# A change to a kernel

A Trainium2 kernel in raw Bass. Each change is traced through the code before it is run; then its result is given, and at the end why.

## The inputs

The reference program's inputs, by name, type and shape:

~~~text
x: float32 [4, 128, 64, 64]
L0_conv_g_w: float32 [64, 128]
L0_conv_g_b: float32 [64]
L0_conv_theta_w: float32 [64, 128]
L0_conv_theta_b: float32 [64]
L0_conv_phi_w: float32 [64, 128]
L0_conv_phi_b: float32 [64]
L0_conv_W_w: float32 [128, 64]
L0_conv_W_b: float32 [128]
L1_conv_Wq: float32 [128, 128]
L1_conv_bq: float32 [128]
L1_conv_Wk: float32 [128, 128]
L1_conv_bk: float32 [128]
L1_conv_Wv: float32 [128, 128]
L1_conv_bv: float32 [128]
~~~

## The kernel

This version passes the check below. Parts that the changes do not touch are left out, as marked.

~~~python
from contextlib import ExitStack
import concourse.bass as bass
from concourse import mybir
ALU = mybir.AluOpType
ACT = mybir.ActivationFunctionType
AX = mybir.AxisListType
F32 = mybir.dt.float32
F32R = mybir.dt.float32r
P = 128
QB = 512
KT = 128
TPG = 2
GC = TPG * QB
SUB = QB // P
P_BUFS = 8
SHARP_BUFS = 6
SLOTS_0 = (2, 3, 4, 5, 0, 1, 6, 7)
SHARED_BUFS = 2
HI_SLOTS = (2, 3, 4, 0, 1)
LO_BUFS = 3
LAG = 4
BATCH = 2
BATCH_AT = 1
PIECES_AT = [[3 if s in three else 2 if s < 14 else 0 for s in range(16)]
# ... lines 25 to 38 stand in the diff
K_LO_AT = 12
V_LO_AT = 13
COPIED = (0, 1)
class Stage:
    def __init__(self, t, layer, b, keys, prev=None, prev_nth=None, prev_b=None, prepares=None, made=None,
                 made_keys=None, prepared_before=None, nxt=None, opening=False, late_values=False):
        self.t, self.layer, self.b, self.keys = t, layer, b, keys
        self.prev, self.prev_nth, self.prev_b = prev, prev_nth, prev_b
        self.prepares, self.made, self.made_keys = prepares, made, made_keys
        self.prepared_before, self.nxt = prepared_before, nxt
        self.opening, self.late_values = opening, late_values
class Step:
    def __init__(self, stage, i, i_known, blocks, pieces_per_block):
        self.stage, self.layer, self.b, self.i, self.i_known = stage, stage.layer, stage.b, i, i_known
        self.parity = i_known % 2
        self.g = stage.t * blocks + i
        self.nth = self.b * blocks + i
        self.opens = i_known == 0
        self.prev = stage.prev if self.opens else self.layer
        self.prev_nth = stage.prev_nth if self.opens else self.nth - 1
        self.prev_b = stage.prev_b if self.opens else self.b
        self.prev_i = blocks - 1 if self.opens else i - 1
        last = i_known == blocks - 1
        self.nxt = self.layer if not last else stage.nxt[0] if stage.nxt else None
        self.nxt_b = self.b if not last else stage.nxt[1] if stage.nxt else None
# ... lines 64 to 69 stand in the diff
        self.next_q = None
        if i_known < blocks - 2:
            self.next_q = (self.layer, self.b, i + 2)
        elif stage.nxt:
            self.next_q = (stage.nxt[0], stage.nxt[1], i_known + 2 - blocks)
CONST_PARTS = (("wt_theta", P), ("wt_phi", P), ("wt_g", P // 2), ("wt_out", P), ("wt_q", P), ("wk", P),
               ("wt_v", P), ("idt", P), ("vec", 8), ("g_bias", 2))
def build(nc, x, consts, out):
    B, C, N = x.shape
    IC = P // 2
    assert C == P and 2 * IC == P and N % (2 * QB) == 0
    BLOCKS = N // QB
    TILES = N // KT
    GROUPS = TILES // TPG
    PIECES = SUB * BLOCKS
    assert all(GROUPS == len(a) and sum(a) == PIECES for a in PIECES_AT)
    assert BLOCKS == 8 and LAG == 4 and GROUPS == 2 * P_BUFS
    ADDS = GROUPS - 1
    TPC = QB // KT
    SCALES = (1.0, float(C) ** -0.5)
    X_PARTS = 4
    pieces = [(t, c) for c in range(BLOCKS) for t in range(SUB)]
    with ExitStack() as ctx:
        def sb(name, shape, dt=F32):
            return ctx.enter_context(nc.sbuf_tensor(name, shape, dt))
        def sem(name):
            return ctx.enter_context(nc.semaphore(name))
        mid = nc.dram_tensor("mid", [B, C, N], F32, kind="Internal").ap()
        scores = ctx.enter_context(nc.psum_tensor("scores", [P, 2, GC], F32))
        rough = ctx.enter_context(nc.psum_tensor("rough", [P, GC], F32))
        acc_out = ctx.enter_context(nc.psum_tensor("acc_out", [P, 2, QB], F32))
        query_max = rough[:, 0:SUB]
        keys_a = [sb(f"keys_a{n}", [P, N], F32R) for n in range(2)]
# ... lines 103 to 115 left out
        whole = sb("whole", [P, QB])
        probs_at = nc.sbuf_base
        probs = sb("probs", [P, P_BUFS, GC])
        sb("p_hi_tail", [P, len(HI_SLOTS) - SHARED_BUFS, GC], F32R)
        p_hi = nc.alloc_sbuf_tensor_at("p_hi", [P, len(HI_SLOTS), GC], F32R,
                                       offset=probs_at + (P_BUFS - SHARED_BUFS) * GC * 4)
        piece_max = sb("piece_max", [P, SUB, BLOCKS])
        sent_sums = sb("sent_sums", [P, 2, TPG, GC])
# ... lines 124 to 132 left out
        part, at = {}, 0
# ... lines 134 to 142 left out
        TH_B, PHI_B, OUT_B, Q_B, K_B, V_B, K_S = (vec[:, i:i + 1] for i in range(7))
# ... lines 144 to 156 left out
        p_phi, h_phi, l_phi = sem("p_phi"), sem("h_phi"), sem("l_phi")
# ... lines 158 to 161 left out
        s_p_lo = sem("s_p_lo")
# ... lines 163 to 171 left out
        s_whole = sem("s_whole")
        s_plus = sem("s_plus")
        s_used = sem("s_used")
# ... lines 175 to 177 left out
        s_sent = [[sem(f"s_sent_{m}_{n}") for n in range(TPG)] for m in range(2)]
# ... lines 179 to 189 left out
        def cols(t, i, n=QB):
            return t[:, bass.ds(i * n, n)] if not isinstance(i, int) else t[:, i * n:(i + 1) * n]
        def image(t, b):
            return t[b] if isinstance(b, int) else t[bass.ds(b, 1)].rearrange("a c n -> (a c) n")
        def settle(eng):
            eng.sem_inc(s_settled[eng], 1)
        def held(c):
            return cols((g_vals, hold)[c // 4], c % 4)
        def rd(ap):
            return ap.bitcast(F32)
# ... lines 200 to 204 left out
        def run_all(eng, block):
            last = BLOCKS - 1
            run_stage(eng, Stage(0, 0, 0, keys=0, prepares="phi", made=1, made_keys=1, nxt=(0, 1, 1), opening=True), block)
            run_stage(eng, Stage(1, 0, 1, keys=1, prev=0, prev_nth=last, prev_b=0, prepares="kv", made=0,
                                 made_keys=0, prepared_before="phi", nxt=(1, 0, 0)), block)
            for b in range(B - 2):
                run_stage(eng, Stage(2 * b + 2, 1, b, keys=0, prev=0, prev_nth=(b + 1) * BLOCKS + last, prev_b=b + 1,
                                     prepares="phi", made=b + 2, made_keys=1, prepared_before="kv",
                                     nxt=(0, b + 2, 1)), block)
                run_stage(eng, Stage(2 * b + 3, 0, b + 2, keys=1, prev=1, prev_nth=b * BLOCKS + last,
                                     prev_b=b, prepares="kv", made=b + 1, made_keys=0, prepared_before="phi",
                                     nxt=(1, b + 1, 0)), block)
            run_stage(eng, Stage(2 * B - 2, 1, B - 2, keys=0, prev=0, prev_nth=(B - 1) * BLOCKS + last, prev_b=B - 1,
                                 prepares="late", made=B - 1, made_keys=1, prepared_before="kv",
                                 nxt=(1, B - 1, 1)), block)
            run_stage(eng, Stage(2 * B - 1, 1, B - 1, keys=1, prev=1, prev_nth=(B - 2) * BLOCKS + last, prev_b=B - 2,
                                 late_values=True), block)
        def slot(st, s):
            return (st.groups_before + s) % SHARP_BUFS if st.layer else SLOTS_0[s % P_BUFS]
        def hi_slot(count):
            return HI_SLOTS[count % len(HI_SLOTS)]
        def hi_part(count):
            return p_hi[:, hi_slot(count)]
        def low_part(count):
            return p_lo[:, count % LO_BUFS]
        def used(g, s):
            return g * GROUPS + s + 1 + P_BUFS
        def added(nth, s):
            return nth * ADDS + max(s, 1) + P_BUFS
        def sent(nth, s):
            return 16 * (nth // 2 * (GROUPS - TPG) // TPG + s // TPG)
        def sent_sem(nth, s):
            return s_sent[nth % 2][s % TPG]
        def summed(eng, nth, s):
            if s in COPIED:
                eng.wait_ge(s_copied[s], 16 * nth + 16)
            else:
                eng.wait_ge(sent_sem(nth, s), sent(nth, s))
        def whole_of(g, s):
            return g * GROUPS + s + 3
        def probs_free_0(eng, st, s):
            if s >= P_BUFS:
                eng.wait_ge(s_used, used(st.g, s - P_BUFS))
                eng.wait_ge(s_plus, added(st.nth, s - P_BUFS))
            elif st.prev == 0:
                eng.wait_ge(s_used, used(st.g - 1, s + P_BUFS))
                eng.wait_ge(s_plus, added(st.prev_nth, s + P_BUFS))
            elif st.prev == 1 and s < SHARP_BUFS:
                eng.wait_ge(s_p_lo, halved(st.prev_nth, GROUPS - SHARP_BUFS + s))
                summed(eng, st.prev_nth, GROUPS - SHARP_BUFS + s)
            elif st.prev == 1:
                eng.wait_ge(s_used, used(st.g - 1, s + P_BUFS))
        def probs_free_1(eng, st, s):
            if s >= SHARP_BUFS or st.prev == 1:
                nth, last = st.nth, s - SHARP_BUFS
# ... lines 260 to 265 stand in the diff
                eng.wait_ge(s_used, used(st.g - 1, last))
                eng.wait_ge(s_plus, added(st.prev_nth, last))
        def shifted(nth, s):
            return nth * GROUPS + s + 1
        def fold(eng, layer, g, nth, parity):
            if layer == 0:
                eng.wait_ge(s_plus, added(nth, GROUPS - 1))
                halves = sums[:, 0:QB], sums[:, QB:GC]
            else:
                eng.wait_ge(sent_sem(nth, 0), sent(nth, GROUPS - 2))
                eng.wait_ge(sent_sem(nth, 1), sent(nth, GROUPS - 1))
                both = sent_sums[:, parity]
                eng.tensor_tensor(both[:, 0], both[:, 0], both[:, 1], ALU.add).then_inc(s_join, 1)
                eng.wait_ge(s_join, nth + 1)
                halves = both[:, 0, 0:QB], both[:, 0, QB:GC]
            eng.wait_ge(s_den, g + 1)
            eng.tensor_tensor(total[:], *halves, ALU.add).then_inc(s_fold, 1)
        def add(eng, st, s):
            if s == 0:
                return
            eng.wait_ge(s_whole, whole_of(st.g, s))
            if s == 1:
                if st.prev is not None:
                    eng.wait_ge(s_fold, st.g - (st.prev == 1))
                eng.tensor_tensor(sums, probs[:, slot(st, 0)], probs[:, slot(st, 1)], ALU.add).then_inc(s_plus, 1)
                return
            eng.wait_ge(s_plus, added(st.nth, s - 1))
            eng.tensor_tensor(sums, sums, probs[:, slot(st, s)], ALU.add).then_inc(s_plus, 1)
        def halved(nth, s):
            return nth * GROUPS + s + 1
        def before(st):
            return st.prev, st.g - 1, st.prev_nth, 1 - st.parity
        def two_banks(m):
            return cols(rough, m % 2)
        four_banks = (rough[:, 0:QB], rough[:, QB:GC], acc_out[:, 0], acc_out[:, 1])
        block = ctx.enter_context(nc.Block())
        @block.sync
        def _(sp):
            sp.dma_start(const_sb[:], consts).then_inc(s_const, 16)
            for k in range(X_PARTS):
                sp.dma_start(probs[:, k], cols(x[0], k, GC)).then_inc(s_x0[k], 16)
                if k == 0:
                    sp.dma_start(x_q[:], cols(image(x, 0), 0)).then_inc(s_xq, 16)
            def load_q(g, layer, b, i):
# ... lines 310 to 313 left out
                sp.dma_start(x_q[:], cols(image((x, mid)[layer], b), i)).then_inc(s_xq, 16)
            def load_residual(g, layer, b, i):
                sp.wait_ge(s_done, g + 2)
                settle(sp)
                sp.dma_start(x_res[:], cols(image((x, mid)[layer], b), i)).then_inc(s_xres, 16)
            def copy_probs(st, s):
                sp.wait_ge(s_whole, whole_of(st.g, s))
                if s == COPIED[0]:
                    sp.wait_ge(s_fold, st.g - (st.prev == 1))
                settle(sp)
                sp.dma_start(sent_sums[:, st.parity, s], probs[:, slot(st, s)]).then_inc(s_copied[s], 16)
            def store_mid(b, i):
                settle(sp)
                sp.dma_start(cols(image(mid, b), i), mid_new[:]).then_inc(s_mid, 16)
            def store_out(b, i):
                settle(sp)
                sp.dma_start(cols(image(out, b), i), result[:]).then_inc(s_stored, 16)
            def load_kv(st, layer, c):
                if layer == 1:
                    sp.wait_ge(s_mid, (st.stage.made * BLOCKS + c) * 16 + 48)
                settle(sp)
                sp.dma_start(x_kv[:], cols(image((x, mid)[layer], st.stage.made), c)).then_inc(s_xkv, 16)
# ... lines 336 to 341 left out
            def load_prep(st):
                kind, made = st.stage.prepares, st.stage.made
                if kind is None:
                    return
                if st.stage.opening:
                    if st.opens:
                        sp.wait_ge(l_phi, BLOCKS + 1)
                        load_kv(st, 0, 0)
                    elif st.i_known < BLOCKS - 1:
                        phi_read(BLOCKS + st.i + 1)
                        load_kv(st, 0, st.i + 1)
                else:
                    if not st.opens:
# ... lines 355 to 360 left out
            def block_program(st):
# ... lines 362 to 367 left out
                if st.prev is not None:
# ... lines 369 to 371 left out
                    else:
                        store_mid(st.prev_b, st.prev_i)
                load_residual(st.g, st.layer, st.b, st.i)
                if st.stage.opening and st.opens:
# ... lines 376 to 379 left out
            sp.wait_ge(s_done, 2 * B * BLOCKS + 2)
            store_out(B - 1, BLOCKS - 1)
            sp.wait_ge(s_stored, 16 * B * BLOCKS + 16)
            sp.wait_ge(s_mid, 16 * B * BLOCKS + 32)
        @block.tensor
        def _(pe):
            mm = nc.tensor.matmul
            def project(place, w, src, done):
                mm(place, w, src, start=True, stop=True).then_inc(done, 1)
            def project_keys(place, w, src, done):
                width = w.shape[1]
                for k in range(TPC):
                    last = mm(place[:, k * width:(k + 1) * width], src[:, k * KT:(k + 1) * KT], w,
                              start=True, stop=True)
                last.then_inc(done, 1)
            def next_queries(g, layer, place):
                pe.wait_ge(s_xq, 16 * g + 16)
                project(place, (wt_theta, wt_q)[layer], x_q[:], p_q)
            def rough_piece(keys, parity, piece, place):
                t, c = piece
                mm(place, qry_a[:, parity, t * P:(t + 1) * P], cols(keys, c), start=True, stop=True).then_inc(s_rough, 1)
            def shift_row(g, parity):
                pe.wait_ge(s_diag, g + 1)
                pe.wait_ge(s_done, g + 1)
                mm(acc_out[:, parity], ones_r[:], diag, start=True, stop=True).then_inc(s_row, 1)
            def score_group(st, s, between=None):
                if st.layer == 1 and s >= 2:
                    pe.wait_ge(s_shifted, shifted(st.nth, s - 2))
                elif s < 2 and st.prev == 1:
                    pe.wait_ge(s_shifted, shifted(st.prev_nth, GROUPS + s - 2))
                else:
                    pe.wait_ge(s_whole, whole_of(st.g, s - 2))
                hi, lo = keys_a[st.stage.keys], keys_b[st.stage.keys]
                g, parity = st.g, st.parity
                qa, qb = qry_a[:, parity], qry_b[:, parity]
                for h in range(TPG):
                    k = slice((s * TPG + h) * KT, (s * TPG + h + 1) * KT)
                    place = scores[:, s % 2, h * QB:(h + 1) * QB]
                    if h == 1 and between is not None:
                        between()
                    if st.layer == 0:
                        mm(place, hi[:, k], qa, start=True, stop=False)
                        if s == 0 and h == 0:
                            pe.wait_ge(s_row_sb, g + 1)
                        last = mm(place, lo[:, k], qb, start=False, stop=True)
                    else:
                        mm(place, hi[:, k], qa, start=True, stop=False)
                        mm(place, lo[:, k], qa, start=False, stop=False)
                        if s == 0 and h == 0:
# ... lines 429 to 439 stand in the diff
                for h in range(TPG):
                    k = slice((s % TPG * TPG + h) * KT, (s % TPG * TPG + h + 1) * KT)
                    hi, lo = v_hi[:, s // TPG, k], v_lo[:, s // TPG, k]
                    at = slice(h * QB, (h + 1) * QB)
                    tile = s * TPG + h
                    mm(acc_out[:, parity], hi, p_high[:, at], start=tile == 0, stop=False)
                    mm(acc_out[:, parity], hi, p_low[:, at], start=False, stop=False)
                    last = mm(acc_out[:, parity], lo, p_high[:, at], start=False, stop=tile == TILES - 1)
                last.then_inc(s_used, 1)
            def value_batch(vals, g, parity, first):
                if first == 0:
                    pe.wait_ge(s_done, g + 1)
                    pe.wait_ge(s_row_sb, g + 1)
                for s in range(first, first + BATCH):
                    pe.wait_ge(s_whole, whole_of(g, s))
                    for h in range(TPG):
                        p = probs[:, SLOTS_0[s % P_BUFS], h * QB:(h + 1) * QB]
                        last = mm(acc_out[h * IC:(h + 1) * IC, parity], cols(vals, s * TPG + h, IC), p,
# ... lines 458 to 471 stand in the diff
                pe.wait_ge(s_y, g + 1)
                pe.wait_ge(s_fold, g + 1)
                for t in range(SUB):
                    last = mm(acc_out[:, parity, 2 * t:2 * t + 2], total[:, t * P:(t + 1) * P], ones[:, 0:2],
                              start=True, stop=True)
                last.then_inc(s_den, 1)
            def reciprocal_rows(g, parity):
                pe.wait_ge(s_rdiag, 2 * g + 2)
                mm(acc_out[:, parity], ones_r[:], rdiag[:, 0], start=True, stop=False)
                mm(acc_out[:, parity], ones_r[:], rdiag[:, 1], start=False, stop=True).then_inc(s_rden, 1)
            def out_projection(g, parity):
                pe.wait_ge(s_norm, g + 1)
                mm(acc_out[:, parity], wt_out, o_sb[:], start=True, stop=True).then_inc(s_wy, 1)
            pe.wait_ge(s_const, 16)
            pe.wait_ge(s_set, 1)
            mm(rough[:, 0:2], wk, ones[:, 0:2], start=True, stop=True)
            mm(rough[:, QB:QB + 2], wt_out, g_bias, start=True, stop=True).then_inc(s_small, 1)
            pe.wait_ge(s_vec, 2)
            next_queries(0, 0, rough[:, 0:QB])
            def first_pieces(c):
                if c == 0:
                    pe.wait_ge(l_q, 1)
                pe.wait_ge(l_phi, c + 2)
                for m in range(c * SUB, (c + 1) * SUB):
                    if m >= SUB:
                        pe.wait_ge(s_reduced, m - SUB + 2)
                    rough_piece(keys_a[0], 0, pieces[m], four_banks[m % SUB])
            for c in range(BLOCKS):
                if c >= 2:
                    pe.wait_ge(h_phi, c - 1)
# ... lines 502 to 514 left out
            def block_program(st):
                at = PIECES_AT[st.layer]
                free_bank = acc_out[:, 1 - st.parity]
                stage = st.stage
                m = 0
                def piece():
                    nonlocal m
                    t, c = pieces[m]
                    if m == 0:
                        pe.wait_ge(h_q, st.g + 2)
                        if st.prev is None:
# ... lines 526 to 529 left out
                    if t == 0 and st.new_keys and st.nxt == 1:
                        pe.wait_ge(s_k_hi, st.nxt_b * BLOCKS + c + 1)
                    if t == 0 and st.new_keys and st.nxt == 0:
                        pe.wait_ge(l_phi, st.nxt_b * BLOCKS + c + 2)
                    pe.wait_ge(s_reduced, st.pieces + m)
                    rough_piece(keys_a[st.nxt_keys], 1 - st.parity, pieces[m], two_banks(m))
                    m += 1
                def project_phi(c, n):
                    pe.wait_ge(s_xkv, 16 * n + 16)
# ... lines 539 to 545 stand in the diff
                        pe.wait_ge(h_g, (st.b + 1) * BLOCKS)
                    if s == 0 and st.opens and st.layer == 1:
                        pe.wait_ge(l_k, (st.b + 1) * BLOCKS + 1)
                    pieces_first = st.layer == 0 and s > 0 and s % BATCH != BATCH_AT
                    if pieces_first:
                        for _ in range(min(at[s], 2)):
                            piece()
                    score_group(st, s, piece if st.layer == 1 and st.nxt is not None and at[s] == 3 else None)
                    if st.nxt is not None and not pieces_first:
                        for _ in range(min(at[s], 2)):
                            piece()
                    if s == ROW_AT and st.nxt is not None:
                        if stage.prepares == "kv":
                            pe.wait_ge(l_v, stage.made * BLOCKS + st.i + 1)
                        if stage.opening and st.i_known < BLOCKS - 1:
                            pe.wait_ge(h_g, BLOCKS + st.i + 2)
                        if stage.prepares == "phi" and not stage.opening:
                            pe.wait_ge(h_g, stage.made * BLOCKS + st.i + 1)
                        if stage.prepares == "late":
                            pe.wait_ge(h_hold, st.i + 1)
# ... lines 566 to 577 stand in the diff
                    if stage.opening and st.opens:
                        if s == OPEN_PHI_AT:
                            project_phi(0, 0)
                        if s == OPEN_G_AT:
                            project_g(0)
                    if stage.prepares == "phi" and not (stage.opening and st.new_keys):
                        c, n = (st.i + 1, st.i + 1) if stage.opening else (st.i, st.g)
                        if s == PHI_AT[st.prev or 0]:
                            project_phi(c, n)
                        if s == G_AT[st.prev or 0]:
                            project_g(c)
                    if s == V_AT and stage.prepares in ("kv", "late"):
                        pe.wait_ge(s_xkv, 16 * st.g + 16)
                        pe.wait_ge(s_done, st.g + 2)
                        project_keys(free_bank, wt_v, x_kv[:], p_v)
# ... lines 593 to 595 left out
                if st.ends:
                    for s in range(GROUPS - LAG, GROUPS):
                        halved_values(st.b, False, st.g, st.nth, st.parity, st.groups_before, s)
# ... lines 599 to 602 left out
        def _(act):
            def copy(dst, src, bias=None, scale=1.0):
                if bias is None:
                    return nc.scalar.activation(dst, src, ACT.Copy)
                return nc.scalar.activation(dst, src, ACT.Identity, bias=bias, scale=scale)
            def scaled(dst, src, scale):
                return nc.scalar.activation(dst, src, ACT.Copy, scale=scale)
# ... lines 610 to 618 stand in the diff
                act.wait_ge(p_g, n + 1)
                copy(cols(vals, c, TPC * IC), src[:, 0:TPC * IC]).then_inc(h_g, 1)
            def make_k(n, keys, c, src):
                act.wait_ge(l_k, n + 1)
                copy(cols(keys_a[keys], c), src, K_B, K_S).then_inc(s_k_hi, 1)
                copy(whole[:], src, K_B, K_S).then_inc(h_k, 1)
            def take_v(n, c, src):
                act.wait_ge(p_v, n + 1)
                copy(v_hi[:, c], src).then_inc(h_v, 1)
            def hold_v(n, c, src):
                act.wait_ge(p_v, n + 1)
                copy(held(c), src).then_inc(h_hold, 1)
            def move_v(g, c):
                act.wait_ge(s_used, used(g, TPG * c + 1))
                act.wait_ge(h_hold, c + 1)
                copy(v_hi[:, c], held(c)).then_inc(h_v, 1)
            def shift_to_row(layer, g, parity):
                act.wait_ge(s_row, g + 1)
                if layer == 0:
                    act.wait_ge(l_q, g + 1)
                    copy(qry_b[0:IC, parity], acc_out[0:IC, parity]).then_inc(s_row_sb, 1)
                else:
                    copy(shift_rows[:, parity], acc_out[:, parity]).then_inc(s_row_sb, 1)
            def reciprocal_diag(g, part):
                act.wait_ge(s_rparts, 2 * g + part + 1)
                for t in range(SUB):
                    last = scaled(rdiag[:, part, t * P:(t + 1) * P], idt, rd(rparts[:, part, t:t + 1]))
                last.then_inc(s_rdiag, 1)
            def take_output(g, parity):
                act.wait_ge(s_used, (g + 1) * GROUPS + P_BUFS)
                act.wait_ge(s_done, g + 2)
                copy(o_sb[:], acc_out[:, parity]).then_inc(s_y, 1)
            def probs_shifted(st, s):
                act.wait_ge(s_shifted, shifted(st.nth, s))
                place = probs[:, slot(st, s)]
                ahead = len(HI_SLOTS)
                act.wait_ge(s_used, used(st.g, s - ahead) if s >= ahead else used(st.g - 1, s + GROUPS - ahead))
                place_hi = hi_slot(st.groups_before + s)
# ... lines 657 to 663 stand in the diff
                probs_free_0(act, st, s)
                nc.scalar.activation(probs[:, slot(st, s)], scores[:, s % 2], ACT.Exp,
                                     scale=SCALES[0]).then_inc(s_whole, 1)
            act.wait_ge(s_const, 16)
            act.wait_ge(s_vec, 2)
            take_q_hi(0, 0, 0, rough[:, 0:QB])
            for c in range(BLOCKS):
                if c >= 2:
                    act.wait_ge(l_phi, c)
                take_phi(c, 0, c, scores[:, c % 2, 0:QB], (whole, x_kv)[c % 2])
# ... lines 674 to 676 left out
            def block_program(st):
                free_bank = acc_out[:, 1 - st.parity]
                stage = st.stage
                def prepare_phi(c, s, phi_at, g_at):
                    n = stage.made * BLOCKS + c
                    if s == phi_at + 1:
# ... lines 683 to 689 stand in the diff
                    if s == K_AT:
                        act.wait_ge(s_xkv, 16 * st.g + 16)
                        if st.opens and stage.prepares == "kv":
                            act.wait_ge(l_phi, (stage.made + 2) * BLOCKS + 1)
                        make_k(stage.made * BLOCKS + st.i, stage.made_keys, st.i, x_kv[:])
                for s in range(GROUPS):
                    if s == ROW_AT and st.nxt is not None:
                        shift_to_row(st.nxt, st.g + 1, 1 - st.parity)
                    if st.prev is not None and s == TAKE_AT[st.prev]:
                        layer, g, _, parity = before(st)
                        take_output(g, parity)
                    if s == GROUPS - 1 and st.next_q:
                        act.wait_ge(s_scores, (st.g + 1) * GROUPS)
                        take_q_hi(st.g + 2, st.next_q[0], st.parity, two_banks(1))
                    if st.layer == 0:
# ... lines 705 to 712 stand in the diff
                        prepare_phi(st.i + 1 if stage.opening else st.i, s, PHI_AT[st.prev or 0], G_AT[st.prev or 0])
                    if stage.prepares in ("kv", "late"):
                        prepare_k(s)
                    if s == V_AT + 1 and stage.prepares == "kv":
# ... lines 717 to 726 stand in the diff
                    reciprocal_diag(st.g, 1)
            run_all(act, block_program)
        @block.vector
        def _(dve):
            def reduce_piece(n, piece, src):
                t, c = piece
                dve.wait_ge(s_rough, n + 1)
                nc.vector.reduce_max(piece_max[:, t, c:c + 1], src, AX.X).then_inc(s_reduced, 1)
# ... lines 735 to 741 left out
                    query_max.unsqueeze(2).to_broadcast([P, SUB, P]), ALU.mult).then_inc(s_diag, 1)
            def shift_scores(st, s):
                dve.wait_ge(s_scores, st.g * GROUPS + s + 1)
                probs_free_1(dve, st, s)
                dve.wait_ge(s_row_sb, st.g + 1)
                nc.vector.tensor_tensor(
# ... lines 748 to 753 stand in the diff
            def split_q(g, layer, parity, src):
                dve.wait_ge(h_q, g + 1)
                nc.vector.scalar_tensor_tensor(out=qry_b[:, parity], in0=src, scalar=(TH_B, Q_B)[layer],
                                               in1=rd(qry_a[:, parity]), op0=ALU.add,
                                               op1=ALU.subtract).then_inc(l_q, 1)
            def reciprocals(g, parity):
                dve.wait_ge(s_den, g + 2)
                den = acc_out[:, parity, 0:2 * SUB].rearrange("p (t c) -> p t c", c=2)[:, :, 0:1]
                rcol = acc_out[:, parity, 2 * SUB:3 * SUB]
# ... lines 763 to 766 left out
                nc.vector.tensor_tensor(rparts[:, 1], rcol, rd(rparts[:, 0]), ALU.subtract).then_inc(s_rparts, 1)
            def normalise(layer, g, nth, parity):
                dve.wait_ge(s_rden, g + 1)
                if layer == 0:
                    nc.vector.tensor_tensor(o_sb[:], o_sb[:], acc_out[:, parity], ALU.mult).then_inc(s_norm, 1)
                else:
                    nc.vector.tensor_tensor(acc_out[:, parity], o_sb[:], acc_out[:, parity],
                                            ALU.mult).then_inc(s_norm, 1)
            def finish(layer, g, nth, parity):
                dve.wait_ge(s_xres, 16 * g + 16)
                if layer == 0:
                    dve.wait_ge(s_wy, nth + 1)
                    dve.wait_ge(s_mid, 16 * nth + 32)
                    src, dst, bias = acc_out[:, parity], mid_new[:], OUT_B
                else:
                    dve.wait_ge(s_norm, g + 1)
                    dve.wait_ge(s_stored, 16 * nth + 16)
                    src, dst, bias = acc_out[:, parity], result[:], V_B
                nc.vector.scalar_tensor_tensor(out=dst, in0=src, scalar=bias, in1=x_res[:],
                                               op0=ALU.add, op1=ALU.add).then_inc(s_done, 1)
            for free, n in ((s_reduced, 1), (s_whole, 2), (s_plus, P_BUFS),
                            (s_den, 1), (s_used, P_BUFS), (s_done, 2), (s_stored, 16),
                            (s_mid, 32), (l_phi, 1), (l_k, 1)):
                dve.sem_inc(free, n)
# ... lines 791 to 798 left out
            nc.vector.tensor_tensor(OUT_B, rough[:, QB:QB + 1], vec[:, 7:8], ALU.add).then_inc(s_vec, 1)
# ... lines 800 to 802 left out
                reduce_piece(m, piece, four_banks[m % SUB])
            shift(0)
            split_q(1, 0, 1, rough[:, 0:QB])
            def block_program(st):
                at = PIECES_AT[st.layer]
                m = 0
# ... lines 809 to 817 stand in the diff
                    if s == DIAG_AT and st.nxt is not None:
                        shift(st.g + 1)
                    if st.layer == 1 and st.nxt is not None and at[s] == 3:
                        reduce_piece(st.pieces + m, pieces[m], two_banks(m))
# ... lines 822 to 827 stand in the diff
                            m += 1
                    if st.layer == 0 and at[s] == 3:
                        reduce_piece(st.pieces + m, pieces[m], two_banks(m))
                        m += 1
                    if s == V_LO_AT and st.stage.prepares == "kv":
                        split_v(st.stage.made * BLOCKS + st.i, st.i, acc_out[:, 1 - st.parity])
                if st.next_q:
                    split_q(st.g + 2, st.next_q[0], st.parity, two_banks(1))
                if st.ends:
# ... lines 837 to 842 left out
        def _(pool):
            def lo_part(dst, w, hi, done):
                nc.gpsimd.tensor_tensor(dst, w, rd(hi), ALU.subtract).then_inc(done, 1)
            def split_phi(n, keys, c, buf):
                pool.wait_ge(h_phi, n + 1)
                at = cols(keys_a[keys], c)[0:IC]
                lo_part(at, buf[0:IC], at, l_phi)
            def split_k(n, keys, c):
                pool.wait_ge(h_k, n + 1)
                lo_part(cols(keys_b[keys], c), whole[:], cols(keys_a[keys], c), l_k)
            def split_held(n, c):
# ... lines 854 to 859 stand in the diff
                elif st.prev == 1:
                    pool.wait_ge(s_used, used(st.g - 1, s + GROUPS - LO_BUFS))
                lo_part(low_part(st.groups_before + s), probs[:, slot(st, s)], hi_part(st.groups_before + s), s_p_lo)
            def send(st, s):
                pool.wait_ge(s_whole, whole_of(st.g, s))
                summed(pool, st.nth, s - TPG)
                settle(pool)
                nc.gpsimd.dma_start(sent_sums[:, st.parity, s % TPG], probs[:, slot(st, s)],
                                    accum_op=ALU.add).then_inc(sent_sem(st.nth, s), 16)
            for n in range(2):
                nc.gpsimd.memset(keys_b[n][0:IC, :].bitcast(F32), 1.0 / IC).then_inc(s_ones, 1)
            for c in range(BLOCKS):
                split_phi(c, 0, c, (whole, x_kv)[c % 2])
# ... lines 873 to 881 stand in the diff
                    if st.layer == 0:
                        add(pool, st, s)
                    if st.layer == 1 and s >= GROUPS - TPG:
                        send(st, s)
                    if st.layer == 1:
                        split_probs(st, s)
                    if st.layer == 1 and s not in COPIED and s < GROUPS - TPG:
# ... lines 889 to 902 stand in the diff
    import numpy as np
    import concourse.bacc as bacc
    from concourse.bass_utils import run_bass_kernel_spmd
    def turned(w):
        return np.asarray(w).T
    def twice(a):
# ... lines 909 to 937 left out
~~~

## The check

Each version is built for the chip and then run in the instruction-level simulator with its race detector on. The run must end, and the outputs must be finite and agree with the reference within bounds. A version can fail by a data race, a semaphore race, a deadlock, NaN or inf, wrong values, a read of memory that it has not written, or a refusal by the build. The simulator fills memory that was never written with NaN and refuses most reads of bytes that still belong to an earlier tile.

## Change 1, to the kernel above

~~~diff
--- before.py
+++ after.py
@@ -25,14 +25,15 @@
              for three in ((6, 8, 10, 12), (7, 8, 10, 12))]
 TAKE_AT = (3, 4)
 FOLD_AT = {None: (None, None), 0: (1, 1), 1: (3, 2)}
-DEN_AT = 5
-RDEN_AT = 8
+DEN_AT = (5, 6)
+RDEN_AT = (8, 9)
 OUT_AT = 10
-FINISH_AT = (11, 9)
-PHI_AT, G_AT = (11, 9), (13, 12)
+FINISH_AT = (11, 10)
+PHI_AT, G_AT = (11, 10), (13, 13)
 OPEN_PHI_AT, OPEN_G_AT = 2, 4
 K_AT, V_AT = 11, 11
-MOVES_AT = ({6: 0, 9: 1, 12: 2}, {5: 3, 7: 4, 9: 5, 11: 6, 13: 7})
+MOVES_AT = {-1: {8: 0, 12: 1}, 0: {4: 2, 6: 3, 8: 4, 10: 5, 12: 6}, 1: {8: 7}}
+WHOLE_OPENING, WHOLE_ENDING = (14, 15), (5, 10)
 NEXT_Q_AT = 14
 DIAG_AT = 14
 ROW_AT = 15
@@ -64,6 +65,13 @@
         self.nxt_keys = stage.keys if not last else stage.nxt[2] if stage.nxt else None
         self.new_keys = last
         self.ends = self.nxt is None
+        self.whole_groups = WHOLE_OPENING if stage.late_values and self.opens else WHOLE_ENDING if self.ends else ()
+        self.moves = {}
+        if stage.late_values:
+            self.moves = MOVES_AT.get(i_known, {})
+        if stage.prepares == "late" and last:
+            self.moves = MOVES_AT[-1]
+        self.held_from = self.g - i_known - 1 if stage.late_values else self.g
         self.pieces = (self.g + 1) * pieces_per_block
         self.groups_before = 2 * blocks * (i_known + (blocks if stage.late_values else 0))
         self.prev_groups_before = 2 * blocks * (blocks - 1) if self.opens else self.groups_before - 2 * blocks
@@ -260,6 +268,10 @@
                 if last < 0:
                     nth, last = st.prev_nth, last + GROUPS
                 eng.wait_ge(s_p_lo, halved(nth, last))
+                if s >= SHARP_BUFS and last in st.whole_groups:
+                    eng.wait_ge(s_used, used(st.g, last))
+                if s < SHARP_BUFS and st.stage.late_values and st.i_known == 1 and last in WHOLE_OPENING:
+                    eng.wait_ge(s_used, used(st.g - 1, last))
                 summed(eng, nth, last)
             else:
                 last = P_BUFS + SLOTS_0.index(s)
@@ -429,11 +441,19 @@
                             pe.wait_ge(l_q, g + 1)
                         last = mm(place, hi[:, k], qb, start=False, stop=True)
                 last.then_inc(s_scores, 1)
-            def halved_values(b, first_block, g, nth, parity, groups_before, s):
+            def whole_values(g, parity, place, s):
+                pe.wait_ge(s_whole, whole_of(g, s))
+                vals = held(s // TPG)
+                for h in range(TPG):
+                    k = slice((s % TPG * TPG + h) * KT, (s % TPG * TPG + h + 1) * KT)
+                    last = mm(acc_out[:, parity], vals[:, k], probs[:, place, h * QB:(h + 1) * QB],
+                              start=False, stop=s == GROUPS - 1 and h == TPG - 1)
+                last.then_inc(s_used, 1)
+            def halved_values(b, first_blocks, g, nth, parity, groups_before, s):
                 if s == 0:
                     pe.wait_ge(s_done, g + 1)
                     pe.wait_ge(s_row_sb, g + 1)
-                if first_block:
+                if first_blocks:
                     pe.wait_ge(l_v, b * BLOCKS + s // TPG + 1)
                 pe.wait_ge(s_p_lo, halved(nth, s))
                 p_high, p_low = hi_part(groups_before + s), low_part(groups_before + s)
@@ -458,14 +478,19 @@
                                   start=s == 0, stop=s == GROUPS - 1)
                     last.then_inc(s_used, 1)
             def values(st, s):
-                if s < LAG and st.prev == 1:
-                    halved_values(st.prev_b, False, st.g - 1, st.prev_nth, 1 - st.parity, st.prev_groups_before,
-                                  GROUPS + s - LAG)
+                if s < LAG and st.prev == 1 and st.stage.late_values and st.i_known == 1 and GROUPS + s - LAG in WHOLE_OPENING:
+                    n = GROUPS + s - LAG
+                    whole_values(st.g - 1, 1 - st.parity, (st.prev_groups_before + n) % SHARP_BUFS, n)
+                elif s < LAG and st.prev == 1:
+                    halved_values(st.prev_b, st.stage.late_values and st.i_known == 1, st.g - 1, st.prev_nth,
+                                  1 - st.parity, st.prev_groups_before, GROUPS + s - LAG)
                 if s == BATCH_AT and st.prev == 0:
                     first = st.stage.opening or (st.opens and st.layer == 0)
                     value_batch(g_first if first else g_vals, st.g - 1, 1 - st.parity, GROUPS - BATCH)
-                if s >= LAG and st.layer == 1:
-                    halved_values(st.b, st.opens, st.g, st.nth, st.parity, st.groups_before, s - LAG)
+                if s >= LAG and st.layer == 1 and s - LAG in st.whole_groups:
+                    whole_values(st.g, st.parity, slot(st, s - LAG), s - LAG)
+                elif s >= LAG and st.layer == 1:
+                    halved_values(st.b, st.opens or (st.stage.late_values and st.i_known == 1), st.g, st.nth, st.parity, st.groups_before, s - LAG)
                 if s > BATCH and s % BATCH == BATCH_AT and st.layer == 0:
                     value_batch(g_first if st.stage.opening else g_vals, st.g, st.parity, s - BATCH - BATCH_AT)
             def denominators(g, parity):
@@ -539,7 +564,10 @@
                     pe.wait_ge(s_done, st.g + 2)
                     project(free_bank, wt_phi, x_kv[:], p_phi)
                 def project_g(c):
-                    pe.wait_ge(h_phi, stage.made * BLOCKS + c + 1)
+                    if st.layer == 1:
+                        pe.wait_ge(l_phi, stage.made * BLOCKS + c + 2)
+                    else:
+                        pe.wait_ge(h_phi, stage.made * BLOCKS + c + 1)
                     project_keys(free_bank, wt_g, x_kv[:], p_g)
                 for s in range(GROUPS):
                     if s == 0 and st.opens and st.layer == 0 and st.prev is not None:
@@ -566,12 +594,12 @@
                         shift_row(st.g + 1, 1 - st.parity)
                     if st.prev is not None:
                         layer, g, nth, parity = before(st)
-                        if s == DEN_AT:
+                        if s == DEN_AT[layer]:
                             denominators(g, parity)
                         if s == OUT_AT and layer == 0:
                             out_projection(g, parity)
                     values(st, s)
-                    if s == RDEN_AT and st.prev is not None:
+                    if st.prev is not None and s == RDEN_AT[st.prev]:
                         reciprocal_rows(st.g - 1, 1 - st.parity)
                     if st.layer == 0 and at[s] == 3:
                         piece()
@@ -610,9 +638,10 @@
             def take_q_hi(g, layer, parity, src):
                 act.wait_ge(p_q, g + 1)
                 copy(qry_a[:, parity], src, (TH_B, Q_B)[layer]).then_inc(h_q, 1)
-            def take_phi(n, keys, c, src, buf):
+            def take_phi(n, keys, c, src, buf=None):
                 act.wait_ge(p_phi, n + 1)
-                copy(buf[0:IC], src[0:IC], PHI_B[0:IC])
+                if buf is not None:
+                    copy(buf[0:IC], src[0:IC], PHI_B[0:IC])
                 copy(cols(keys_b[keys], c)[IC:P], src[IC:P], PHI_B[IC:P])
                 copy(cols(keys_a[keys], c), src, PHI_B).then_inc(h_phi, 1)
             def take_g(n, vals, c, src):
@@ -657,7 +686,8 @@
                 if st.prev == 0 and place_hi < SHARED_BUFS and s < ahead:
                     act.wait_ge(s_plus, added(st.prev_nth, GROUPS - SHARED_BUFS + place_hi))
                     act.wait_ge(s_used, used(st.g - 1, GROUPS - SHARED_BUFS + place_hi))
-                nc.scalar.activation(p_hi[:, place_hi], place, ACT.Exp, scale=SCALES[1])
+                if s not in st.whole_groups:
+                    nc.scalar.activation(p_hi[:, place_hi], place, ACT.Exp, scale=SCALES[1])
                 nc.scalar.activation(place, place, ACT.Exp, scale=SCALES[1]).then_inc(s_whole, 1)
             def probs_direct(st, s):
                 act.wait_ge(s_scores, st.g * GROUPS + s + 1)
@@ -683,7 +713,7 @@
                         act.wait_ge(l_phi, n + 1)
                         if st.opens and not stage.opening:
                             act.wait_ge(l_k, (stage.made - 1) * BLOCKS + 1)
-                        take_phi(n, stage.made_keys, c, free_bank, whole)
+                        take_phi(n, stage.made_keys, c, free_bank, whole if stage.layer == 0 else None)
                     if s == g_at + 1:
                         take_g(n, g_vals, c, free_bank)
                 def prepare_k(s):
@@ -705,8 +735,8 @@
                         probs_direct(st, s)
                     if st.layer == 1:
                         probs_shifted(st, s)
-                    if s in (DEN_AT + 1, DEN_AT + 2) and st.prev is not None:
-                        reciprocal_diag(st.g - 1, s - DEN_AT - 1)
+                    if st.prev is not None and s - DEN_AT[st.prev] in (1, 2):
+                        reciprocal_diag(st.g - 1, s - DEN_AT[st.prev] - 1)
                     if stage.opening and st.opens:
                         prepare_phi(0, s, OPEN_PHI_AT, OPEN_G_AT)
                     if stage.prepares == "phi" and not (stage.opening and st.new_keys):
@@ -717,10 +747,8 @@
                         take_v(stage.made * BLOCKS + st.i, st.i, free_bank)
                     if s == V_AT + 1 and stage.prepares == "late":
                         hold_v(stage.made * BLOCKS + st.i, st.i, free_bank)
-                    if stage.prepares == "late" and st.new_keys and s in MOVES_AT[0]:
-                        move_v(st.g, MOVES_AT[0][s])
-                    if stage.late_values and st.opens and s in MOVES_AT[1]:
-                        move_v(st.g - 1, MOVES_AT[1][s])
+                    if s in st.moves:
+                        move_v(st.held_from, st.moves[s])
                 if st.ends:
                     take_output(st.g, st.parity)
                     reciprocal_diag(st.g, 0)
@@ -748,6 +776,11 @@
                     probs[:, slot(st, s)].rearrange("p (h c) -> p h c", c=QB),
                     scores[:, s % 2].rearrange("p (h c) -> p h c", c=QB),
                     shift_rows[:, st.parity].unsqueeze(1).to_broadcast([P, TPG, QB]), ALU.add).then_inc(s_shifted, 1)
+            def split_phi(n, keys, c, src):
+                dve.wait_ge(h_phi, n + 1)
+                at = cols(keys_a[keys], c)[0:IC]
+                nc.vector.scalar_tensor_tensor(out=at, in0=src[0:IC], scalar=PHI_B[0:IC], in1=rd(at),
+                                               op0=ALU.add, op1=ALU.subtract).then_inc(l_phi, 1)
             def split_v(n, c, src):
                 dve.wait_ge(h_v, n + 1)
                 nc.vector.tensor_tensor(v_lo[:, c], src, rd(v_hi[:, c]), ALU.subtract).then_inc(l_v, 1)
@@ -809,9 +842,9 @@
                 for s in range(GROUPS):
                     if st.prev is not None:
                         layer, g, nth, parity = before(st)
-                        if s == DEN_AT + 1:
+                        if s == DEN_AT[layer] + 1:
                             reciprocals(g, parity)
-                        if s == RDEN_AT + 1:
+                        if s == RDEN_AT[layer] + 1:
                             normalise(layer, g, nth, parity)
                         if s == FINISH_AT[layer]:
                             finish(layer, g, nth, parity)
@@ -822,6 +855,8 @@
                         m += 1
                     if st.layer == 1:
                         shift_scores(st, s)
+                    if st.layer == 1 and st.stage.prepares == "phi" and s == PHI_AT[st.prev] + 2:
+                        split_phi(st.stage.made * BLOCKS + st.i, st.stage.made_keys, st.i, acc_out[:, 1 - st.parity])
                     if st.nxt is not None:
                         for _ in range(min(at[s], 2)):
                             reduce_piece(st.pieces + m, pieces[m], two_banks(m))
@@ -854,6 +889,9 @@
                 pool.wait_ge(h_v, n + 1)
                 lo_part(v_lo[:, c], held(c), v_hi[:, c], l_v)
             def split_probs(st, s):
+                if s in st.whole_groups:
+                    pool.sem_inc(s_p_lo, 1)
+                    return
                 pool.wait_ge(s_whole, whole_of(st.g, s))
                 if s >= LO_BUFS:
                     pool.wait_ge(s_used, used(st.g, s - LO_BUFS))
@@ -873,9 +911,6 @@
             def block_program(st):
                 stage = st.stage
                 for s in range(GROUPS):
-                    if stage.late_values and st.opens and s - 1 in MOVES_AT[1]:
-                        c = MOVES_AT[1][s - 1]
-                        split_held(st.b * BLOCKS + c, c)
                     if s == FOLD_AT[st.prev][st.layer]:
                         layer, g, nth, parity = before(st)
                         fold(pool, layer, g, nth, parity)
@@ -889,14 +924,13 @@
                         send(st, s)
                     if stage.opening and st.opens and s == OPEN_PHI_AT + 1:
                         split_phi(BLOCKS, stage.made_keys, 0, whole)
-                    if s == PHI_AT[st.prev or 0] + 1 and stage.prepares == "phi" and not (stage.opening and st.new_keys):
-                        c = st.i + 1 if stage.opening else st.i
-                        split_phi(stage.made * BLOCKS + c, stage.made_keys, c, whole)
+                    if stage.opening and s == PHI_AT[0] + 1 and not st.new_keys:
+                        split_phi(stage.made * BLOCKS + st.i + 1, stage.made_keys, st.i + 1, whole)
                     if s == K_LO_AT and stage.prepares in ("kv", "late"):
                         split_k(stage.made * BLOCKS + st.i, stage.made_keys, st.i)
-                    if stage.prepares == "late" and st.new_keys and s - 1 in MOVES_AT[0]:
-                        c = MOVES_AT[0][s - 1]
-                        split_held(stage.made * BLOCKS + c, c)
+                    if s - 1 in st.moves:
+                        c = st.moves[s - 1]
+                        split_held((stage.b if stage.late_values else stage.made) * BLOCKS + c, c)
             run_all(pool, block_program)
 def kernel(x, L0_conv_g_w, L0_conv_g_b, L0_conv_theta_w, L0_conv_theta_b, L0_conv_phi_w, L0_conv_phi_b,
            L0_conv_W_w, L0_conv_W_b, L1_conv_Wq, L1_conv_bq, L1_conv_Wk, L1_conv_bk, L1_conv_Wv, L1_conv_bv):
~~~

### Trace

1. Hunks in order.
 - Constants: DEN_AT, RDEN_AT, FINISH_AT, PHI_AT, G_AT are indexed by the previous layer. MOVES_AT is keyed by block (-1, 0, 1). WHOLE_OPENING is (14, 15) and WHOLE_ENDING is (5, 10).
 - Step: adds whole_groups, moves, held_from.
 - probs_free_1: adds s_used waits for whole groups.
 - PE: adds whole_values, which reads held() and probs. halved_values gets a wider l_v flag. project_g waits on l_phi in layer 1.
 - ACT: take_phi may skip `whole`. p_hi is not written for whole groups. Moves are rescheduled.
 - DVE: adds split_phi, reading acc_out's free bank and incrementing l_phi.
 - Pool: split_probs becomes `pool.sem_inc(s_p_lo, 1)` for whole groups. The layer 1 split_phi is gone. split_held is rescheduled.

2. Tail pipeline with prev == 1. PE consumes groups 12..15 at s=0..3 and ACT takes the output at 4. Denominators run at PE 6, reciprocals at DVE 7, diagonals at ACT 7 and 8, rows at PE 9, and normalise then finish at DVE 10. `if s == RDEN_AT[layer] + 1` stands before the finish line, so s_norm is issued first. project_phi at PE 10 waits `s_done, st.g + 2`, which finish supplies before shift_scores(10). With prev == 0 the numbers stay 5, 8, 11. No cycle appears.

3. Does DVE's split_phi collide with PE or ACT on the free bank? It waits h_phi n+1, incremented by ACT's last copy of that bank. project_g waits l_phi n+2. l_phi starts at 1 and gains one per chunk, so chunk n leaves n+2. For made=2, c=0, n=16: h_phi 17, l_phi 18. The accesses follow PE, ACT, DVE, PE, then ACT's take_g after p_g. The bank is kept apart.

4. Operand legality of that split: in0 is PSUM, the scalar PHI_B[0:IC] and in1 are SBUF, and the output is keys_a in place. Only one tensor input is in PSUM, and all start at partition 0. ACT's three copies complete in FIFO order before h_phi. Skipping `whole` leaves no reader, since the Pool split for layer 1 was removed too. l_phi now has splits on two engines incrementing it, but `prepare_phi` waits `l_phi, n + 1` before chunk n, so the Pool increments of the opening precede DVE's first split.

5. Deadlock around l_phi. Layer 1 piece counts accumulate to 27 after s=11. At s=12 PE does piece 27 (c=6) inside score_group, then piece 28 (c=7, t=0), which in the last block waits on l_phi for chunk 7. DVE at s=12 reduces 27, shifts group 12, whose scores are complete, then splits phi (10 + 2 = 12). ACT made h_phi at s=11. The wait is met. In the first block, prev == 0, the split is at DVE 13 and project_g at PE 13, after score_group(13). That is also met.

6. Moves. In the last "late" block, c=0 at s=8 needs used(g, 1), done at PE 5, and c=1 at s=12 needs group 3, done at PE 7. In late block 0, held_from = g-1: c=2..6 at s=4, 6, 8, 10, 12. c=6 needs used(g-1, 13), done at PE s=1. In block 1, held_from = g-2 and c=7 goes at s=8. Chunk 7's older readers are groups 14 and 15 of the late stage's last block; block 0 reads held(7) instead. h_v and l_v run B*8-8+c+1 in order.

7. Can PE wait for a split that waits for PE? Block 0, group 4 at PE 8 needs Pool's split after Pool s=5. split_probs(5) needs used 2, done at PE 6. Group 6 at PE 10 needs Pool 7, which needs used 4 from PE 8. Group 10 at PE 14 needs Pool 11, which needs used 8 from PE 12. Group 12 is consumed in block 1 at s=0, and Pool 13 needs used 10 from PE 14. Each is earlier.

8. Groups 14 and 15 of block 1 are read in block 2, where the l_v flag is False. Is chunk 7 ordered? split_held(7) is at Pool s=9, and split_probs(14) follows on Pool with its own s_p_lo increment, which PE awaits. The Trainium skill's GPSIMD page gives per-core FIFO and completion when all eight cores are done, so the later increment implies the earlier write. v_hi follows through h_v.

9. Whole values. held(7), held(2), held(5) were written by hold_v, and PE waited h_hold up to 8 at ROW_AT. No printed work in the final stage rewrites g_vals; hold's placement is left out. probs is awaited through s_whole. start is False, and group 0 started the bank. stop falls on group 15, h=1. The ending tail, 12..15, contains no whole group.

10. Slot reuse. Block 1, s=4 and 5 reuse the slots of groups 14 and 15, with waits used(g-1, 14) and used(g-1, 15), met at PE s=2 and 3. In the ending block s=11 reuses group 5's slot and waits used(g, 5), met at PE 9. Group 10's slot has no later user there. The p_hi and p_lo rings still advance by s_used, which whole_values increments.

11. Can `pool.sem_inc(s_p_lo, 1)` pass an unfinished split? In the ending block split_probs(4) is issued, then send(4), then the bare increment at s=5. The Trainium skill's PSUM page says a trailing sequencer increment is not a completion signal. s_p_lo could then read halved(nth, 4) before lo(4) lands. PE's wait for group 4 comes at s=8, after value group 3, and DVE's at s=10; timing separates them, no semaphore does. Whether sem_inc is treated as such an increment by the build and detector is not shown. send(4)'s DMA stands between but waits on other semaphores. This stays open as a possible semaphore race.

12. Weighing. Buffers, banks, counts and cycles close on printed waits. The only open item is step 11, possible rather than certain. The riskiest new access is otherwise the DVE read of the free bank, closed by `pe.wait_ge(l_phi, stage.made * BLOCKS + c + 2)`. The forecast is a pass, with a semaphore race as the main alternative.

Verdict before the run: it passes the check (chance of passing: 60 in 100).

### Result

The version failed with a semaphore race.

~~~text
SemaphoreRace: Pool (I-37157) increments semaphore 127:s_p_lo from 501 to 502 and is not ordered after PE (I-18302)'s wait for it >= 499, which can be met by Pool (I-37138) (incremented it to 499) and also by this update: on hardware the wait may pass after either.
~~~

## Trying a fix

Step 11 found this fault. With nth 31, 499 is group 2's count and 501 group 4's; 502 is group 5's bare `pool.sem_inc(s_p_lo, 1)`. Pool must first wait for its own preceding count. That placement also covers groups 10, 14 and 15.

~~~diff
--- before.py
+++ after.py
@@ -891,4 +891,5 @@
             def split_probs(st, s):
                 if s in st.whole_groups:
+                    pool.wait_ge(s_p_lo, halved(st.nth, s - 1))
                     pool.sem_inc(s_p_lo, 1)
                     return
~~~

Waiting for `halved(st.nth, s - 1)` puts the bare increment after every earlier one; for group 5 it waits for 501. The splits already issued supply that count, and group 15 takes it from group 14's increment, so no cycle is added. Counts and space stay as they were. The main risk is a hidden fault in the new readers of `held` or the free bank, since the placement of `hold` is not printed. Chance of passing: 83 in 100.

The patched version passed the check.

The pass confirms the cause, and the patch cures the fault in the simulator; the patched version was not run on a chip. It gives up Pool's running ahead past its unfinished splits at groups 5, 10 and 14; at group 15 the wait is already met by group 14's increment. "Pool must first wait for its own preceding count" is too strong: an increment carried by a Pool drain should also order it, though that was not tried. The whole-value matmuls and the changed schedule stay.

## Why change 1 failed

An increment that a wait did not count is safe when it is ordered after that wait, or after the increments that the wait counted. The bare increment had neither order. The Trainium skill's PSUM page says that the sequencer waits only for earlier work to be dispatched. Before the change, `lo_part` carried every increment of `s_p_lo`, so the increments came in Pool's completion order. On a chip, PE could read an unfinished `p_low`; this was not run.

The trace in hindsight. Step 11 asked the right question but did not draw the conclusion. It wrote "timing separates them, no semaphore does" and then left the item as merely possible. An order that only timing gives is already the fault.

It looked at the wait for group 4 and did not run over the earlier waits that one stray increment can meet. PE's wait for group 2 comes at s=6, one step after Pool's s=5, and a split of group 2 still in flight is enough to make it pass early.

Step 7 recorded that Pool 7 needs used 4. By the same rule a normal split at s=5 would wait for used 2, which the early `return` skips. That wait alone would not have saved the bare increment: it says nothing of splits 3 and 4, whose counts PE still awaits. What was lost is the completion order of the splits, which the patched version restores.

Step 11 also left open how the build and the detector treat `sem_inc`. For the chip, the PSUM page that it used already lists semaphore operations as sequencer instructions. Step 4 counts three ACT copies, but in layer 1 `buf` is None and `take_phi` makes two; its argument does not depend on the number. Step 12 weighed the item as possible rather than certain, and the forecast of a pass rested on that.

To carry over. When a compute instruction that raises a counting semaphore is replaced by a bare `sem_inc`, check every consumer's wait for a lower count: the bare increment is safe when it is ordered, by a semaphore or by completion and not by timing, after that wait or after the increments that the wait counts.
